# A change to a kernel

A Trainium2 kernel in Tile. Each change is traced through the code before it is run; then its result is given, and at the end why.

## The inputs

The reference program's inputs, by name, type and shape:

~~~text
L0_attn_x: float32 [2, 1024, 128]
L0_attn_Wg_w: float32 [128, 128]
L0_attn_Wg_b: float32 [128]
L0_attn_Wr_w: float32 [128, 128]
L0_attn_Wr_b: float32 [128]
L0_attn_Wk_w: float32 [128, 128]
L0_attn_Wk_b: float32 [128]
L0_attn_Wv_w: float32 [128, 128]
L0_attn_Wv_b: float32 [128]
L0_attn_Wo_w: float32 [128, 128]
L0_attn_Wo_b: float32 [128]
L0_attn_mg: float32 [128]
L0_attn_mr: float32 [128]
L0_attn_mk: float32 [128]
L0_attn_mv: float32 [128]
L0_attn_w: float32 [16, 8]
L0_attn_u: float32 [16, 8]
L0_ffn_Wqkv: float32 [6, 128, 3072]
L0_ffn_q_scale: float32 [6, 64]
L0_ffn_k_scale: float32 [6, 64]
L0_ffn_Wo: float32 [6, 1024, 128]
L0_ffn_ln_g: float32 [6, 128]
L0_ffn_ln_b: float32 [6, 128]
L0_ffn_W1: float32 [6, 128, 682]
L0_ffn_b1: float32 [6, 682]
L0_ffn_W2: float32 [6, 341, 128]
L0_ffn_b2: float32 [6, 128]
L0_c: float32 [2, 128]
L0_wmod: float32 [128, 768]
L1_attn_w_qkv: float32 [3072, 128]
L1_attn_w_out: float32 [128, 1024]
L1_attn_rel_bias: float32 [255, 16]
L1_ffn_gate_w: float32 [128, 8]
L1_ffn_w1: float32 [8, 128, 512]
L1_ffn_b1: float32 [8, 512]
L1_ffn_w2: float32 [8, 512, 128]
L1_ffn_b2: float32 [8, 128]
L1_c: float32 [2, 128]
L1_wmod: float32 [128, 768]
~~~

## The kernel

This version passes the check below. Parts that the changes do not touch are left out, as marked.

~~~python
from contextlib import ExitStack
import numpy as np
import concourse.bass as bass
import concourse.tile as tile
from concourse import mybir
F32 = mybir.dt.float32
AF = mybir.ActivationFunctionType
ALU = mybir.AluOpType
AX = mybir.AxisListType
PSUM = bass.MemoryType.PSUM
B, N, D = 2, 1024, 128
T = B * N
SEG = 512
NSEG = T // SEG
PER_B = N // SEG
TT = SEG // 128
# ... lines 17 to 19 left out
NP = H // 2
# ... lines 21 to 28 left out
G0, GD = 16, 8
E = 8
F1 = 512
NREL = 255
NKT = N // 128
# ... lines 34 to 40 stand in the diff
C_B2 = C_LNB + DEPTH
C_B1 = C_B2 + DEPTH
C_C0 = C_B1 + DEPTH * 6
C_C1 = C_C0 + B
C_EB1 = C_C1 + B
# ... lines 46 to 49 left out
NTT = N // 128
NCONST = K_TAB + 4 * NTT * DH
class WindowStep:
    def __init__(self, layer, seg, first):
        self.layer, self.seg, self.first, self.start = layer, seg, first, seg % PER_B == 0
# ... lines 55 to 59 left out
        self.step, self.t, self.before = step, t, before
class Net:
# ... lines 62 to 75 left out
    def psum(self, es, name, singles, doubles):
        self.ps1 = None
        if singles:
            self.ps1 = es.enter_context(
                self.tc.tile_pool(name=f"{name}_ps1", bufs=singles, space=PSUM)
            )
        if doubles:
            self.ps2 = es.enter_context(
                self.tc.tile_pool(name=f"{name}_ps2", bufs=doubles, space=PSUM)
# ... lines 85 to 96 left out
    def get(self, pool, shape, tag, bufs=None):
        self.n += 1
        return pool.tile(shape, F32, tag=tag, name=f"{tag}{self.n}", bufs=bufs)
    def col(self, i, rows=128):
        return self.cols[:rows, i : i + 1]
    def transposed(self, parts):
        ps = self.bank()
        for i, part in enumerate(parts):
# ... lines 105 to 107 left out
    def turn_table_loads(self):
        home = self.ctx.enter_context(
            self.tc.tile_pool(name="rel_turned", bufs=1, space=bass.MemoryType.DRAM)
        )
        self.rel = home.tile([H, 512], F32, tag="rel", name="rel_turned")
# ... lines 113 to 119 left out
        return self.get(pool, [128, H, DH], tag, bufs=bufs).rearrange("p h d -> p (h d)")
# ... lines 121 to 124 left out
    def modulation(self, which, wm, s):
        nc = self.nc
        ps = self.bank()
        for j in range(6):
            nc.tensor.matmul(
                ps[:, j * B : (j + 1) * B], wm[:, j * D : (j + 1) * D], s, start=True, stop=True
            )
        mod = self.const.tile([128, 6, B], F32, tag=f"mod{which}", name=f"mod{which}")
        nc.vector.tensor_copy(mod.rearrange("p j b -> p (j b)"), ps[:, : 6 * B])
# ... lines 134 to 136 left out
    def clamped_gates(self, mod):
        nc = self.nc
        for j in (2, 5):
            g = mod[:, j]
            size = self.small([128, B], "gsize")
# ... lines 142 to 144 left out
            sign = self.small([128, B], "gsign")
            nc.vector.tensor_scalar(sign, g, 0.0, 2.0, ALU.is_ge, ALU.mult)
            nc.vector.scalar_tensor_tensor(g, sign, -1.0, size, ALU.add, ALU.mult)
    def recurrence_loads(self):
# ... lines 149 to 166 left out
        self.load_attention(self.steps[0])
        return wm, self.load_modulation(1)
    def silu(self):
        nc = self.nc
        c = self.cols[:, C_C0 : C_C0 + 2 * B]
        s = self.small([128, 2 * B], "silu")
# ... lines 173 to 175 left out
    def recurrence_weights(self):
# ... lines 177 to 188 left out
        for w, m in ((self.w_now, mix), (self.w_old, rest)):
            nc.gpsimd.tensor_tensor(
                w, self.w_sq[:, :4], m.unsqueeze(2).to_broadcast([128, 4, D]), ALU.mult
# ... lines 192 to 197 left out
    def centred_by_two(self, out, blocks, mv, rstd, less):
        for i in range(TT):
            src = blocks[:, i * 128 : (i + 1) * 128]
            if i % 2 == 0:
                self.nc.vector.tensor_scalar(
                    out[:, i], src, mv[:, i, 0:1], rstd[:, i : i + 1], ALU.subtract, ALU.mult
                )
            else:
                self.nc.scalar.activation(
                    out[:, i], src, AF.Identity, bias=less[:, i : i + 1], scale=rstd[:, i : i + 1]
# ... lines 208 to 216 left out
    def rec_h(self, s, xn):
        b, i = s // PER_B, s % PER_B
        ps = self.transposed([xn[:, k] for k in range(TT)])
# ... lines 220 to 226 left out
    def rec_mixed(self, ps, j, s):
        b, i = s // PER_B, s % PER_B
# ... lines 229 to 232 left out
        else:
            mm(ps[:, 1:], old, h[:, : SEG - 1], start=False, stop=False)
            mm(ps[:, 0:1], old, h[:, N - 1 :], start=False, stop=True)
    def banks(self, n):
        if self.ps1 is not None:
            return [self.bank() for _ in range(n)]
        ps = self.two()
        return [ps[:, i] for i in range(n)]
    def rec_keys(self, s):
        ps = self.banks(2)
# ... lines 243 to 246 left out
        (ps,) = self.banks(1)
# ... lines 248 to 251 left out
        self.nc.scalar.activation(kv, ps, AF.Identity, bias=self.col(C_BK))
    def rec_values(self, s, ps=None):
# ... lines 254 to 257 left out
    def rec_scanned(self, s):
        nc = self.nc
        b, i = s // PER_B, s % PER_B
        ps = kv = self.rec_ps.pop(s)
# ... lines 262 to 265 left out
        if i < PER_B - 1:
# ... lines 267 to 270 left out
        (ps,) = self.banks(1)
# ... lines 272 to 276 left out
        (ps,) = self.banks(1)
        self.rec_mixed(ps, 0, s)
        g = self.gate[s] = self.get(self.work, [128, SEG], tag, bufs=bufs)
        self.nc.scalar.activation(g, ps, AF.Sigmoid, bias=self.col(C_BG))
    def mean_matrices(self):
        nc = self.nc
        heads = self.ident.rearrange("p (g c) -> p g c", c=GD)
        own = self.small([128, G0], "own_head")
        nc.vector.tensor_reduce(own, heads, AX.X, ALU.add)
        nc.vector.tensor_scalar(
            self.head_mean.rearrange("p (g c) -> p g c", c=GD),
            own.unsqueeze(2).to_broadcast([128, G0, GD]),
# ... lines 289 to 292 left out
        nc.vector.tensor_tensor(self.less_head, self.ident, self.head_mean, ALU.subtract)
# ... lines 294 to 298 left out
        (ps,) = self.banks(1)
        nc.tensor.matmul(ps, self.less_head, self.rw[s], start=True, stop=True)
# ... lines 301 to 304 left out
        (ps,) = self.banks(1)
        nc.tensor.matmul(ps, mean, self.kv[s], start=True, stop=True)
        nc.scalar.activation(ps, ps, AF.Ln, bias=self.eps)
        nc.scalar.activation(ps, ps, AF.Exp, scale=-0.5)
# ... lines 309 to 313 left out
    def rec_residual(self, s):
        nc = self.nc
        b = s // PER_B
        (ps,) = self.banks(1)
# ... lines 318 to 321 left out
        nc.scalar.activation(x, ps, AF.Identity, bias=self.out_bias[:, b : b + 1])
    def rec_out(self, s):
        nc = self.nc
        b = s // PER_B
        (ps,) = self.banks(1)
# ... lines 327 to 329 left out
    def first_centred(self, s):
        nc = self.nc
        b = s // PER_B
        (ps,) = self.banks(1)
        nc.tensor.matmul(ps, self.less_all, self.x1[s], start=True, stop=True)
        nc.scalar.activation(self.kv[s], ps, AF.Square)
        nc.scalar.mul(self.rw[s], ps, self.mod0[:, 4, b : b + 1])
    def first_deviation(self, s):
        self.deviation_of(s, self.all_mean.to_broadcast([128, 128]))
    def first_scaled(self, s, st=None):
        nc = self.nc
        b = s // PER_B
# ... lines 342 to 352 left out
    def opening(self, es, tiles):
        nc = self.nc
        first, own, other, late = 0, 1, PER_B, PER_B + 1
        zero, one, two = tiles[:3]
# ... lines 357 to 366 left out
        self.h = [px[:, b * N : (b + 1) * N] for b in range(B)]
        self.rec_moments(first)
        self.rec_moments(own)
        self.rec_deviations(first)
        normed = self.rec_centred(first)
        self.mod0 = self.modulation(0, wm0, silu[:, :B])
        self.rec_deviations(own)
        self.rec_h(first, normed)
        normed = self.rec_centred(own)
        self.rec_h(own, normed)
        self.rec_moments(other)
        self.rec_deviations(other)
# ... lines 379 to 413 left out
        self.steps[0].weights = self.loaded[0]
# ... lines 415 to 489 left out
    def plan_windows(self, es, depth=DEPTH):
        self.wp = es.enter_context(self.tc.tile_pool(name="win_w", bufs=1, side="left"))
        self.right = ExitStack()
        self.wp_right = self.right.enter_context(
            self.tc.tile_pool(name="win_w_right", bufs=1, side="right")
        )
        self.order = [b * PER_B + i for i in range(PER_B) for b in range(B)]
        self.rot = [None, None]
        self.steps = [
            WindowStep(layer, s, k == 0) for layer in range(depth) for k, s in enumerate(self.order)
        ]
# ... lines 501 to 507 left out
    def first_block(self):
        tc = self.tc
        with ExitStack() as es:
            self.work = es.enter_context(tc.tile_pool(name="win", bufs=2, side="left"))
            self.work_right = self.right.enter_context(
                tc.tile_pool(name="win_right", bufs=2, side="right")
            )
            self.x1, self.x2, self.inputs = {}, {}, {}
            tiles, at = [], {}
# ... lines 517 to 522 left out
            engines = {
# ... lines 524 to 535 left out
    def window_end(self, tiles):
        second, last = tiles[-2:]
# ... lines 538 to 541 left out
        for st in self.steps[-4:-2]:
# ... lines 543 to 596 left out
    def window_pipeline(self, tiles):
# ... lines 598 to 600 left out
        for n in range(len(tiles)):
            now, next_, after, third = (tile_at(n + i) for i in range(4))
            last, second, before = (tile_at(n - i) for i in range(1, 4))
# ... lines 604 to 701 left out
        ps = self.two()
# ... lines 703 to 718 left out
        st.weights, wv, self.wo = self.loaded
        ps = self.two()
# ... lines 721 to 760 left out
        st.y = self.inputs[st.layer, st.seg]
# ... lines 762 to 764 left out
        nc, work = self.nc, self.work_right
        before = None if st.start else self.step_of[st.layer, st.seg - 1]
# ... lines 767 to 774 left out
    def rotary(self, st, a):
        nc = self.nc
        if st.seg < PER_B:
            rot = self.rot[a] = self.get(self.work_right, [128, 2, TT, DH], f"rot{a}")
            t0 = (st.seg % PER_B) * TT
            half = DH // 2
            sc = self.scales[:, a, st.layer]
            for kind in range(2):
# ... lines 783 to 785 left out
                for lo, width, other in ((0, DH, 0),) if kind == 0 else ((0, half, half), (half, half, 0)):
                    nc.gpsimd.tensor_tensor(
                        rot[:, kind, :, lo : lo + width],
                        tab[:, :, lo : lo + width],
                        sc[:, other : other + width].unsqueeze(1).to_broadcast([128, TT, width]),
                        ALU.mult,
                    )
        st.rot[a] = self.rot[a]
    def projected(self, x, a, ps=None):
        self.n += 1
        if a == 0:
            x.qk, x.sq = [None, None], [None, None]
# ... lines 798 to 813 left out
    def rotated(self, x, a, ps):
# ... lines 815 to 818 left out
        dst = x.qk[a] = self.get(self.work_right, [128, H, DH], f"qk{a}", bufs=3)
        nc.vector.tensor_tensor(
            dst,
            ps.rearrange("p a (h d) -> p (a h) d", d=DH),
            cos.unsqueeze(1).to_broadcast([128, H, DH]),
# ... lines 824 to 826 left out
        nc.vector.tensor_tensor(
            x.turned,
            halves[:, :, ::-1],
            sin.rearrange("p (e d) -> p e d", e=2).unsqueeze(1).to_broadcast([128, H, 2, half]),
            ALU.mult,
        )
    def summed(self, x, a):
        self.nc.vector.tensor_reduce(x.ss[:, a], x.sq[a], AX.X, ALU.add)
    def added(self, x, a):
        self.nc.gpsimd.tensor_tensor(
            x.qk[a], x.qk[a], x.turned.rearrange("p h e d -> p h (e d)"), ALU.add
# ... lines 838 to 843 left out
    def scaled(self, x, a, engine):
        engine.tensor_tensor(
            x.qk[a], x.qk[a], x.inv[:, a].unsqueeze(2).to_broadcast([128, H, DH]), ALU.mult
# ... lines 847 to 854 left out
    def heads(self, x):
        nc = self.nc
        x.qT = self.get(self.work_right, [128, NP, 128], "qT", bufs=1)
        for a, dst in ((0, x.qT), (1, x.kT[:, :, WIN:])):
            ps = self.two()
            flat = x.qk[a].rearrange("p h d -> p (h d)")
# ... lines 861 to 872 left out
        ps = x.scores = self.two()
# ... lines 874 to 885 left out
    def biased(self, x):
        nc = self.nc
        m = K_MASK + (KEYS if x.step.start and x.t == 0 else 0)
        mask = self.fixed[:, m : m + KEYS].unsqueeze(1).to_broadcast([128, H, KEYS])
# ... lines 890 to 895 left out
    def less_maximum(self, x):
        self.nc.gpsimd.tensor_tensor(
            x.p, x.p, x.max.unsqueeze(2).to_broadcast([128, H, KEYS]), ALU.subtract
# ... lines 899 to 901 left out
    def normalized(self, x):
# ... lines 903 to 906 left out
        nc.gpsimd.tensor_tensor(
            x.p, x.p, den.unsqueeze(2).to_broadcast([128, H, KEYS]), ALU.mult
# ... lines 909 to 911 left out
        ps = self.two()
# ... lines 913 to 924 left out
    def mixed_tokens(self, x):
        nc = self.nc
        x.px = self.get(self.work, [128, 4, H, BLK], "px", bufs=1)
        pairs = x.mixed = [self.two() for _ in range(2)]
        for old in range(2):
            for blk in range(4):
                r = slice(blk * BLK, (blk + 1) * BLK)
                nc.tensor.matmul(
                    pairs[blk // 2][:, blk % 2].rearrange("p (h q) -> p h q", q=BLK),
# ... lines 934 to 972 left out
        ps = self.two()
# ... lines 974 to 977 left out
        st.xn = self.get(self.work, [128, TT, 128], "wn_xn", bufs=1)
# ... lines 979 to 981 left out
        st.rstd = self.rstd(st.moments)
        st.less = self.small([128, TT], "wn_less")
# ... lines 984 to 997 left out
        st.w1, st.w2 = self.glu_weights
        st.hn = self.get(self.work, [128, SEG], "xf", bufs=2)
        self.scaled_features(st.xn, st.hn, self.col(C_LNG + st.layer), self.col(C_LNB + st.layer))
        st.u = []
    def glu_hidden(self, st, j):
# ... lines 1003 to 1005 left out
        ps = self.two()
# ... lines 1007 to 1014 left out
        st.u.append(u)
    def glu_outputs(self, st):
        nc = self.nc
        ps = self.two()
        for j, (f0, fn) in enumerate(FF_CHUNKS):
# ... lines 1020 to 1025 left out
    def second_block_opened(self):
        nc, io, tc = self.nc, self.io, self.tc
        def pool(name, bufs):
            return self.right.enter_context(tc.tile_pool(name=name, bufs=bufs, side="right"))
        self.right = self.ctx.enter_context(ExitStack())
        self.mw, self.moe = pool("moe_w", 1), pool("moe", 2)
        self.pieces, self.routed, self.ew = [], {}, {}
        self.right = self.ctx.enter_context(ExitStack())
        self.aw, self.att = pool("att_w", 1), pool("att", 2)
# ... lines 1035 to 1038 left out
        self.ah = [self.get(self.att, [128, N], "ah") for _ in range(B)]
        self.aqk, self.av = {}, {}
        self.load_routing()
    def first_norms(self, i):
        self.norm_pieces(self.x2[i], self.ah[0][:, i * SEG : (i + 1) * SEG], 1, 0, 0)
# ... lines 1044 to 1047 left out
    def second_block(self):
        tc = self.tc
        ET = mybir.EngineType
        engines = {ET.PE, ET.DVE, ET.Activation}
        with ExitStack() as es:
            self.disp = es.enter_context(tc.tile_pool(name="dispatch", bufs=1, side="left"))
            self.homes = es.enter_context(
                tc.tile_pool(name="dispatch_dram", bufs=1, space=bass.MemoryType.DRAM)
            )
            self.dispatch_tables()
            self.choice, self.plan, self.share, self.gathered, self.early = {}, {}, {}, {}, {}
            self.heads_out = es.enter_context(tc.tile_pool(name="att_out", bufs=1, side="left"))
            with ExitStack() as at:
                self.psum(at, "two", 0, 4)
                work = at.enter_context(tc.tile_pool(name="att_left", bufs=2, side="left"))
                self.onehot = lambda: self.get(work, [128, N], "ap", bufs=6)
                with tc.manual_schedule(engines=engines):
                    self.attention(work)
            self.right.close()
            self.psum(es, "moe", 5, 0)
            self.rows = es.enter_context(tc.tile_pool(name="moe_rows", bufs=2, side="left"))
            rest = es.enter_context(tc.tile_pool(name="moe_rest", bufs=2, side="left"))
            self.psh = es.enter_context(tc.tile_pool(name="moe_psh", bufs=3, space=PSUM))
            self.onehot = lambda: self.get(rest, [128, N], "onehot", bufs=2)
            with tc.manual_schedule(engines=engines | {ET.SP}):
                self.experts(rest)
    def next_piece(self):
        if self.pieces:
            self.pieces.pop(0)()
    def attention(self, work):
        nc = self.nc
        tiles = [(b, c, t) for b in range(B) for c in range(NP) for t in range(NKT)]
        probs, turned = {}, {}
        qk, v = self.aqk, self.av
        oT = {}
        for n in range(len(tiles) + 3):
# ... lines 1084 to 1086 left out
            if n < len(tiles):
                b, c, t = tiles[n]
                scores = self.attention_scores(qk[b, c], t)
                if t >= NKT - 2:
                    self.attention_biased(qk[b, c], scores, t)
                negs = self.attention_maxima(scores)
            if before:
                second = self.attention_transposes(work, before[1], nc.vector.tensor_copy)
                turned[n - 2] = first, second
            if n < len(tiles):
                probs[n] = self.attention_probs(work, scores, negs)
            if last:
                lb, lc, lt = tiles[n - 3]
                if lc == 0 and lt == 0:
                    oT[lb] = self.get(self.heads_out, [128, NP, N], "aoT", bufs=1)
                self.attention_outputs(v[lb, lc], oT[lb], lc, lt, last)
            self.next_piece()
            if n >= len(tiles):
                self.next_piece()
            if last and lc == NP - 1 and lt % TT == TT - 1:
# ... lines 1107 to 1112 stand in the diff
                    qk[coming] = self.attention_qk(*coming)
                else:
                    v[coming] = self.attention_v(*coming)
            if n < len(tiles) and (b, c, t) == (0, NP - 3, 0):
                for i in range(PER_B):
                    self.norm_pieces(self.x2[PER_B + i], self.ah[1][:, i * SEG : (i + 1) * SEG], 1, 0, 1)
    def attention_qk(self, b, c):
        nc, h = self.nc, self.ah[b]
        out = []
        for a, tag in ((0, "aq"), (1, "ak")):
            ps = self.two_banks()
            for i in range(PER_B):
# ... lines 1125 to 1131 left out
            t = self.get(self.att, [128, N], tag)
# ... lines 1133 to 1137 left out
            out.append(t)
        return *out, [self.relative_bias(2 * c + par) for par in range(2)]
    def attention_v(self, b, c):
        nc, h = self.nc, self.ah[b]
        ps = self.two_banks()
# ... lines 1143 to 1150 left out
        v = self.get(self.att, [128, NKT, 128], "av")
        nc.scalar.copy(v.rearrange("p (a t) d -> p a (t d)", a=2), ps)
        return v
    def relative_bias(self, head):
        nc = self.nc
        t = self.get(self.att, [128, 3 * 128], "abias", bufs=4)
# ... lines 1157 to 1165 stand in the diff
        tok = slice(t * 128, (t + 1) * 128)
        scores = [self.two_banks() for _ in range(2)]
        for j in range(2):
            for par in range(2):
# ... lines 1170 to 1174 left out
    def attention_biased(self, qk, scores, t):
        f0, width = (128, 256) if t == NKT - 1 else (128, 128)
        for ps, bias in zip(scores, qk[2]):
            first = ps[:, 0, 0:width]
            self.nc.vector.tensor_tensor(first, first, bias[:, f0 : f0 + width][:, ::-1], ALU.add)
    def attention_maxima(self, scores):
        negs = []
        for ps in scores:
            neg = self.small([128, 1], "a_neg")
            self.nc.vector.tensor_reduce(neg, ps, AX.XY, ALU.max, negate=True)
            negs.append(neg)
        return negs
    def attention_probs(self, work, scores, negs):
        nc = self.nc
        probs = []
        for ps, neg in zip(scores, negs):
            p = self.get(work, [128, N], "ap", bufs=6)
# ... lines 1192 to 1197 left out
            probs.append(p)
# ... lines 1199 to 1201 left out
        ps = self.two_banks()
# ... lines 1203 to 1218 left out
    def attention_projected(self, seg, oT):
        nc = self.nc
        b, i = seg // PER_B, seg % PER_B
        ps = self.bank()
# ... lines 1223 to 1226 left out
        self.x3 = self.get(self.stream, [128, SEG], "x", bufs=NSEG + 1)
        nc.vector.scalar_tensor_tensor(self.x3, ps, self.mod1[:, 2, b : b + 1], self.x2[seg], ALU.mult, ALU.add)
    def norm_pieces(self, src, out, scale, bias, b, keep=None, home=None):
        nc, mod, st = self.nc, self.mod1, {}
        def tokens():
            ps = self.transposed([src[:, i * 128 : (i + 1) * 128] for i in range(TT)])
            xn = st["xn"] = keep if keep is not None else self.get(self.moe, [128, TT, 128], "ln_xn", bufs=2)
            nc.scalar.copy(xn.rearrange("p i d -> p (i d)"), ps)
        def moments():
            mv = st["mv"] = self.small([128, TT, 2], "ln_mv")
            for i in range(TT):
                one = self.small([128, 6], "ln_st")
                nc.vector.bn_stats(one, st["xn"][:, i])
                nc.vector.bn_aggr(mv[:, i], one)
        def centred():
            rstd = self.small([128, TT], "ln_rstd")
            nc.scalar.activation(rstd, st["mv"][:, :, 1], AF.Ln, bias=self.eps)
            nc.scalar.activation(rstd, rstd, AF.Exp, scale=-0.5)
            less = self.small([128, TT], "ln_less")
            nc.gpsimd.tensor_tensor(less, st["mv"][:, :, 0], rstd, ALU.mult)
            nc.gpsimd.tensor_scalar(less, less, -1.0, 1.0, ALU.mult, ALU.mult)
            xc = st["xc"] = self.get(self.moe, [128, TT, 128], "ln_xc", bufs=2)
            for i in range(TT):
                nc.scalar.activation(
                    xc[:, i],
                    st["xn"][:, i],
                    AF.Identity,
                    bias=less[:, i : i + 1],
# ... lines 1255 to 1261 stand in the diff
                out, ps, AF.Identity, bias=mod[:, bias, b : b + 1], scale=mod[:, scale, b : b + 1]
            )
        self.pieces += [tokens, moments, centred, scaled]
    def load_routing(self):
# ... lines 1266 to 1270 left out
    def spread_gates(self):
        nc = self.nc
        self.gates = self.get(self.mw, [128, B, D], "gates")
        for b in range(B):
            ps = self.bank()
            nc.tensor.matmul(
                ps[:, :D],
                self.mod1[:, 5, b : b + 1].to_broadcast([128, 128]),
# ... lines 1279 to 1283 left out
    def dispatch_tables(self):
        nc, io = self.nc, self.io
        self.count = self.get(self.disp, [128, 128], "count")
# ... lines 1287 to 1289 left out
        self.firsts = self.get(self.disp, [128, ROWS + 1], "firsts")
        nc.gpsimd.iota(
            self.firsts, [[128, ROWS + 1]], base=0, channel_multiplier=0, allow_small_or_imprecise_dtypes=True
        )
        self.pair = self.get(self.disp, [128, 2 * NKT], "pair")
        nc.gpsimd.iota(
            self.pair, [[128, 2 * NKT]], base=1, channel_multiplier=1, allow_small_or_imprecise_dtypes=True
        )
        self.spare = self.get(self.disp, [128, ROWS], "spare")
        nc.gpsimd.iota(
            self.spare,
            [[128, ROWS]],
            base=2 * N + 1,
# ... lines 1303 to 1305 left out
        self.ones = self.get(self.disp, [128, 128], "ones")
        nc.gpsimd.memset(self.ones, 1.0)
        self.earlier = self.get(self.disp, [128, 128], "earlier")
        nc.vector.tensor_scalar(self.earlier, self.count, self.pair[:, 0:1], 0.0, ALU.subtract, ALU.is_ge)
        def home(name, shape):
            return self.homes.tile(shape, F32, tag=name, name=name)
        self.table = home("expert_rows", [E, 128, EW])
# ... lines 1313 to 1315 left out
                out=self.table[e, :, F1 : 2 * F1].rearrange("p (c d) -> p c d", d=D),
                in_=io["ew2"][e].rearrange("(c p) d -> p c d", p=128),
            )
        nc.sync.dma_start(
# ... lines 1320 to 1351 stand in the diff
        def moments():
            nc.vector.tensor_copy(tokens.rearrange("p i d -> p (i d)"), st["ps"])
            mv = st["mv"] = self.small([128, TT, 2], "ln_mv")
            for i in range(TT):
                one = self.small([128, 6], "ln_st")
                nc.vector.bn_stats(one, tokens[:, i])
                nc.vector.bn_aggr(mv[:, i], one)
        def deviations():
            rstd = st["rstd"] = self.small([128, TT], "ln_rstd")
            nc.scalar.activation(rstd, st["mv"][:, :, 1], AF.Ln, bias=self.eps)
            nc.scalar.activation(rstd, rstd, AF.Exp, scale=-0.5)
        def centred():
            rstd, less = st["rstd"], self.small([128, TT], "ln_less")
            nc.vector.scalar_tensor_tensor(less, st["mv"][:, :, 0], -1.0, rstd, ALU.mult, ALU.mult)
            xc = st["xc"] = self.get(self.moe, [128, TT, 128], "ln_xc", bufs=2)
            for i in range(TT):
# ... lines 1368 to 1374 stand in the diff
        return dict(turned=turned, moments=moments, deviations=deviations, centred=centred, scaled=scaled)
    def dispatch(self, b):
        nc, st = self.nc, {}
        sel, cw = self.choice[b]
        pool = self.disp
        def get(shape, name, dtype=F32):
            self.n += 1
            return pool.tile(shape, dtype, tag=name, name=f"{name}{self.n}", bufs=1)
        def summed():
# ... lines 1384 to 1387 left out
        def counted():
            ps = st["ps"] = self.bank()
            flat = [x.rearrange("p t e -> p (t e)") for x in (sel, st["upto"])]
            nc.tensor.matmul(ps[:, : NKT * E], self.earlier, flat[0], start=True, stop=False)
# ... lines 1392 to 1396 left out
        def placed():
            ps = st["ps"]
            over = get([128, E, NKT], "over")
            nc.vector.tensor_tensor(
                over,
                ps[:, NKT * E : NKT * E + E].unsqueeze(2).to_broadcast([128, E, NKT]),
                self.firsts[:, :NKT].unsqueeze(1).to_broadcast([128, E, NKT]),
# ... lines 1404 to 1409 left out
            nc.vector.tensor_tensor(below, tri, used.unsqueeze(1).to_broadcast([128, E, E]), ALU.mult)
            first = get([128, E], "first")
            nc.vector.tensor_reduce(first, below, AX.X, ALU.add)
            own = st["own"] = get([128, NKT, E], "own")
            nc.vector.scalar_tensor_tensor(
                own,
                first.unsqueeze(1).to_broadcast([128, NKT, E]),
# ... lines 1417 to 1419 left out
                ALU.add,
            )
            nc.vector.tensor_tensor(own, own, sel, ALU.mult)
            slot = st["slot"] = get([128, 2, NKT], "slot")
# ... lines 1424 to 1429 stand in the diff
            nc.vector.tensor_tensor(
                done,
                end.unsqueeze(1).to_broadcast([128, ROWS, E]),
                self.count[:, :ROWS].unsqueeze(2).to_broadcast([128, ROWS, E]),
                ALU.is_le,
            )
            ended = get([128, ROWS], "ended")
            nc.vector.tensor_reduce(ended, done, AX.X, ALU.add)
# ... lines 1438 to 1443 stand in the diff
            nc.vector.tensor_tensor(
                past,
                slot.unsqueeze(2).to_broadcast([128, 2 * NKT, ROWS + 1]),
                self.firsts.unsqueeze(1).to_broadcast([128, 2 * NKT, ROWS + 1]),
                ALU.is_ge,
            )
            row = get([128, 2 * NKT], "row")
            nc.vector.tensor_reduce(row, past[:, :, 1:], AX.X, ALU.add)
            place = st["place"] = get([128, 2 * NKT], "place")
            nc.vector.scalar_tensor_tensor(place, row, -128.0, slot, ALU.mult, ALU.add)
            ids = st["ids"] = get([128, 2 * NKT, ROWS], "ids")
            nc.vector.tensor_tensor(ids, past[:, :, :ROWS], past[:, :, 1:], ALU.subtract)
            pair = self.pair.unsqueeze(2).to_broadcast([128, 2 * NKT, ROWS])
            nc.vector.tensor_tensor(ids, ids, pair, ALU.mult)
        def hot(c):
            h = self.onehot().rearrange("p (t f) -> p t f", f=128)
            nc.vector.tensor_tensor(
                h,
                st["place"][:, c * NKT : (c + 1) * NKT].unsqueeze(2).to_broadcast([128, NKT, 128]),
                self.count.unsqueeze(1).to_broadcast([128, NKT, 128]),
# ... lines 1464 to 1466 left out
        def listed():
            ps = st["list"] = self.bank()
            for i in range(2 * NKT):
                nc.tensor.matmul(
                    ps[:, :ROWS],
                    st["hot", i // NKT][:, i % NKT],
                    st["ids"][:, i],
                    start=i == 0,
                    stop=i == 2 * NKT - 1,
# ... lines 1476 to 1492 stand in the diff
            nc.vector.tensor_tensor(
                own, own, slot[:, 1].unsqueeze(2).to_broadcast([128, NKT, E]), ALU.is_equal
            )
            nc.vector.tensor_tensor(own, own, cw, ALU.mult)
            nc.vector.tensor_reduce(share[:, 1], own, AX.X, ALU.add)
            nc.vector.tensor_tensor(own, cw, own, ALU.subtract)
            nc.vector.tensor_reduce(share[:, 0], own, AX.X, ALU.add)
            self.share[b] = share
        return dict(
# ... lines 1502 to 1507 stand in the diff
            listed=listed,
            numbered=numbered,
            shared=shared,
        )
    def routing(self, h, sel, cw):
        nc, work = self.nc, self.moe
# ... lines 1514 to 1525 left out
        def chosen():
            other = lg.unsqueeze(2).to_broadcast([128, TT, E, E])
            own = lg.unsqueeze(3).to_broadcast([128, TT, E, E])
            above = self.get(work, [128, TT, E, E], "above", bufs=1)
            nc.vector.tensor_tensor(above, other, own, ALU.is_gt)
            same = self.get(work, [128, TT, E, E], "same", bufs=1)
            nc.vector.tensor_tensor(same, other, own, ALU.is_equal)
            tri = self.fixed[:, K_TRI : K_TRI + E * E].unsqueeze(1).to_broadcast([128, TT, E * E])
# ... lines 1534 to 1538 left out
        def exponentials():
            mx = self.small([128, TT], "r_max")
            nc.vector.tensor_reduce(mx, lg, AX.X, ALU.max)
            nc.vector.tensor_tensor(cw, lg, mx.unsqueeze(2).to_broadcast([128, TT, E]), ALU.subtract)
            nc.scalar.activation(cw, cw, AF.Exp)
        def weights():
# ... lines 1545 to 1548 left out
            nc.vector.tensor_tensor(cw, cw, den.unsqueeze(2).to_broadcast([128, TT, E]), ALU.mult)
# ... lines 1550 to 1552 left out
        st = {}
# ... lines 1554 to 1564 left out
    def experts(self, work):
        order = [(b, j) for b in range(B) for j in range(ROWS)]
        feats, hidden, weights = {}, {}, dict(self.early)
        gathered, loads = self.gathered, len(self.early)
        norm, route = self.late
        slots = self.dispatch(1)
        steps = self.late_steps(work, norm, route, slots)
# ... lines 1572 to 1578 stand in the diff
                feats[n] = self.row_features(work, order[n][0], gathered.pop(order[n]))
            if 0 <= n - 2 < len(order):
                hidden[n - 2] = self.row_hidden(work, feats.pop(n - 2), weights[n - 2])
            if 0 <= n - 4 < len(order):
# ... lines 1583 to 1591 stand in the diff
    def late_steps(self, work, norm, route, slots):
        steps = {}
        def at(n, *what):
            steps.setdefault(n, []).extend(what)
        at(0, norm["turned"])
        at(1, norm["moments"])
        at(2, norm["deviations"])
        at(4, norm["centred"])
        at(5, norm["scaled"])
# ... lines 1601 to 1611 stand in the diff
        at(26, route["weights"], slots["shared"])
        for i in range(PER_B):
            acc = self.routed[PER_B + i][1] = self.get(work, [128, TT, D], "acc1", bufs=PER_B)
            turned, biases = self.bias_pieces(self.choice[1][1][:, i * TT : (i + 1) * TT], acc)
            at(27 + 3 * i, turned)
            at(28 + 3 * i, biases)
            at(29 + 3 * i, lambda i=i: self.token_base(work, PER_B + i))
        pairs = {}
        def load(t):
            pairs[t] = self.pairs_loaded(work, 0, t)
        for t in range(NKT):
            at(36 + t // 2, lambda t=t: load(t))
# ... lines 1624 to 1640 stand in the diff
            engines={mybir.EngineType.SP},
            min_val=0,
            max_val=E - 1,
            skip_runtime_bounds_check_because="the expert is clamped",
        )
        w = self.get(work, [128, EW], "row_w", bufs=bufs)
        nc.sync.dma_start(out=w, in_=self.table[bass.ds(e, 1)].rearrange("o p c -> (o p) c"))
        return w
    def row_features(self, work, b, x):
        nc = self.nc
        ps = self.bank()
# ... lines 1652 to 1660 left out
        ps = self.psh.tile([128, 512], F32, tag="hid", name=f"hid{self.n}")
# ... lines 1662 to 1674 left out
    def row_outputs(self, work, b, j, hid, w):
        nc = self.nc
        ps = self.bank()
        for c in range(F1 // 128):
            nc.tensor.matmul(
                ps[:, :D],
                hid[:, c],
                w[:, F1 + c * D : F1 + (c + 1) * D],
# ... lines 1683 to 1696 stand in the diff
        gate = self.gates[:, seg // PER_B].unsqueeze(1).to_broadcast([128, TT, D])
        nc.vector.tensor_tensor(acc, acc, gate, ALU.mult)
        nc.vector.tensor_tensor(acc, acc, tokens, ALU.add)
# ... lines 1700 to 1713 stand in the diff
        seg, i = b * PER_B + t // TT, t % TT
        acc = self.routed[seg][1]
        for c in range(2):
            nc.vector.scalar_tensor_tensor(
# ... lines 1718 to 1729 left out
def _shape_consts():
    f = np.float32
    c = np.zeros((128, NCONST), f)
# ... lines 1733 to 1743 left out
    t = np.arange(N, dtype=f)
# ... lines 1745 to 1747 left out
    power = ((t - f(N // 2)) / f(WIN // 2)).astype(f)
# ... lines 1749 to 1757 left out
def _layout(v):
# ... lines 1759 to 1763 left out
    b1 = np.zeros((DEPTH, 2, 3 * 128), z)
# ... lines 1765 to 1798 left out
def kernel(**inputs):
# ... lines 1800 to 1813 left out
    return r.results[0]["out_0"].reshape(B, N, D)
~~~

## The check

Each version is built for the chip and then run in the instruction-level simulator with its race detector on. The run must end, and the outputs must be finite and agree with the reference within bounds. A version can fail by a data race, a semaphore race, a deadlock, NaN or inf, wrong values, a read of memory that it has not written, or a refusal by the build. The simulator fills memory that was never written with NaN and refuses most reads of bytes that still belong to an earlier tile. Tile gives a tile its slot at its first write; tiles of one tag take their slots in the order in which the code first writes them, while other ready work may be reordered; a deadlock over slots is found when the kernel is built.

## Change 1, to the kernel above

~~~diff
--- before.py
+++ after.py
@@ -34,7 +34,6 @@
 NEG = -3e38
 ROWS = 2 * NKT + E - 1
 EW = 2 * F1 + F1 // 128
-GATHER = 13
 C_MG, C_MR, C_MK, C_MV, C_BG, C_BR, C_BK, C_BV, C_BO, C_W, C_U = range(11)
 C_LNG = 11
 C_LNB = C_LNG + DEPTH
@@ -1107,6 +1106,10 @@
                 seg = lb * PER_B + lt // TT
                 self.attention_projected(seg, oT[lb])
                 self.expert_tokens(seg)
+            if n == 1:
+                self.biases_less(qk[0, 0])
+            if n < len(tiles) and t == 6 and n + NKT - t < len(tiles):
+                self.biases_less(qk[tiles[n + NKT - t][:2]])
             if n < len(tiles) and t in (3, 5) and n + NKT - t < len(tiles):
                 coming = tiles[n + NKT - t][:2]
                 if t == 3:
@@ -1157,9 +1160,12 @@
         nc.sync.dma_start(
             out=t, in_=bass.AP(self.rel.tensor, head * 512 + 1, [[1, 128], [1, 3 * 128]])
         )
-        r = self.get(self.att, [128, 3 * 128], "abiasr", bufs=4)
-        nc.gpsimd.tensor_tensor(r, t, t[:, 0:1].to_broadcast([128, 384]), ALU.subtract)
-        return r
+        return t
+    def biases_less(self, qk):
+        for i, t in enumerate(qk[2]):
+            r = self.get(self.att, [128, 3 * 128], "abiasr", bufs=4)
+            self.nc.gpsimd.tensor_tensor(r, t, t[:, 0:1].to_broadcast([128, 384]), ALU.subtract)
+            qk[2][i] = r
     def attention_scores(self, qk, t):
         nc = self.nc
         q, k, _ = qk
@@ -1255,7 +1261,7 @@
                     scale=rstd[:, i : i + 1],
                 )
             if home is not None:
-                nc.sync.dma_start(out=home, in_=xc)
+                self.centred[home] = xc
         def scaled():
             ps = self.transposed([st["xc"][:, i] for i in range(TT)])
             nc.scalar.activation(
@@ -1320,32 +1326,40 @@
             out=self.table[:, :, 2 * F1 :].rearrange("e p c -> p e c"),
             in_=self.cols[:, C_EB1 : C_EB1 + E * 4].rearrange("p (e c) -> p e c", e=E),
         )
-        self.centred_rows = [home(f"centred{b}", [N, D]) for b in range(B)]
-        self.puts = [[], []]
+        self.slot_rows = [home(f"slot_rows{b}", [ROWS * 128, D]) for b in range(B)]
+        zeros = self.disp.tile([128, ROWS, D], F32, tag="slots0_0", name="zeros", bufs=1)
+        nc.gpsimd.memset(zeros, 0.0)
+        for rows in self.slot_rows:
+            nc.sync.dma_start(
+                out=rows.rearrange("(j p) d -> p j d", p=128),
+                in_=zeros,
+            )
+        self.puts, self.sends, self.centred = [[], []], [[], []], {}
         self.pair_rows = [home(f"outputs{b}", [2 * N + ROWS * 128, D]) for b in range(B)]
     def expert_tokens(self, seg):
         b, i = seg // PER_B, seg % PER_B
         tokens = self.get(self.moe, [128, TT, D], "x_tok", bufs=NSEG)
         h = self.get(self.moe, [128, SEG], "mh", bufs=1)
-        rows = self.centred_rows[b][i * SEG : (i + 1) * SEG].rearrange("(i p) d -> p i d", p=128)
         if i == 0:
             self.choice[b] = [self.get(self.disp, [128, NKT, E], f"{n}{b}") for n in ("sel", "cw")]
         sel, cw = (c[:, i * TT : (i + 1) * TT] for c in self.choice[b])
         route = self.routing(h, sel, cw)
         self.routed[seg] = [tokens, None]
         if seg == NSEG - 1:
-            self.late = self.late_norm(self.x3, h, b, tokens, rows), route
+            self.late = self.late_norm(self.x3, h, b, tokens), route
             return
-        self.norm_pieces(self.x3, h, 4, 3, b, keep=tokens, home=rows)
+        self.norm_pieces(self.x3, h, 4, 3, b, keep=tokens, home=(b, i))
         self.pieces += [route[k] for k in ("logits", "exponentials", "chosen", "weights")]
         if b == 0:
             acc = self.routed[seg][1] = self.get(self.moe, [128, TT, D], "macc", bufs=PER_B)
             self.pieces += self.bias_pieces(cw, acc)
         if b == 0 and i == PER_B - 1:
             steps = self.dispatch(b)
-            order = "summed counted placed split hot0 hot1 listed numbered shared".split()
-            self.pieces += [steps[k] for k in order] + [self.first_rows]
-    def late_norm(self, src, out, b, tokens, rows):
+            self.pieces += [steps[k] for k in ("summed", "counted", "placed")]
+            self.pieces += [lambda i=i: steps["sent"](i) for i in range(2 * NKT)]
+            self.pieces += [steps[k] for k in "split hot0 hot1 listed numbered shared".split()]
+            self.pieces.append(self.first_rows)
+    def late_norm(self, src, out, b, tokens):
         nc, mod, st = self.nc, self.mod1, {}
         def turned():
             st["ps"] = self.transposed([src[:, i * 128 : (i + 1) * 128] for i in range(TT)])
@@ -1368,7 +1382,7 @@
                 nc.vector.tensor_scalar(
                     xc[:, i], tokens[:, i], rstd[:, i : i + 1], less[:, i : i + 1], ALU.mult, ALU.add
                 )
-            nc.sync.dma_start(out=rows, in_=xc)
+            self.centred[b, PER_B - 1] = xc
         def scaled():
             ps = self.transposed([st["xc"][:, i] for i in range(TT)])
             nc.vector.tensor_scalar(out, ps, mod[:, 4, b : b + 1], mod[:, 3, b : b + 1], ALU.mult, ALU.add)
@@ -1424,6 +1438,8 @@
             nc.vector.tensor_reduce(slot[:, 1], own, AX.X, ALU.max)
             nc.vector.tensor_reduce(slot[:, 0], own, AX.X, ALU.add)
             nc.vector.tensor_tensor(slot[:, 0], slot[:, 0], slot[:, 1], ALU.subtract)
+            index = st["index"] = get([128, 2, NKT], f"index{b}", mybir.dt.uint32)
+            nc.vector.tensor_copy(index, slot)
             end = get([128, E], "end")
             nc.vector.tensor_tensor(end, first, used, ALU.add)
             done = get([128, ROWS, E], "done")
@@ -1438,6 +1454,15 @@
             expert = get([128, ROWS], f"expert{b}", mybir.dt.int32)
             nc.vector.tensor_scalar(expert, ended, E - 1.0, None, ALU.min)
             st["expert"] = expert
+        def sent(i):
+            c, t = i % 2, i // 2
+            put = nc.gpsimd.indirect_dma_start(
+                self.slot_rows[b],
+                bass.IndirectOffsetOnAxis(st["index"][:, c, t : t + 1], axis=0),
+                self.centred[b, t // TT][:, t % TT],
+                None,
+            )
+            self.put(self.sends[b], put)
         def split():
             slot = st["slot"].rearrange("p c t -> p (c t)")
             past = get([128, 2 * NKT, ROWS + 1], "past")
@@ -1476,17 +1501,11 @@
                 )
         def numbered():
             ps = st["list"][:, :ROWS]
-            pair = get([128, ROWS], "pairs")
-            nc.vector.tensor_scalar(pair, ps, -1.0, 0.0, ALU.add, ALU.max)
-            second = get([128, ROWS], "second")
-            nc.vector.tensor_scalar(second, pair, float(N), float(N), ALU.is_ge, ALU.mult)
-            tokens = get([128, ROWS], f"tokens{b}", mybir.dt.uint32)
-            nc.vector.tensor_tensor(tokens, pair, second, ALU.subtract)
             spare = get([128, ROWS], "spares")
             nc.vector.scalar_tensor_tensor(spare, ps, 0.5, self.spare, ALU.is_lt, ALU.mult)
             homes = get([128, ROWS], f"homes{b}", mybir.dt.uint32)
             nc.vector.scalar_tensor_tensor(homes, ps, -1.0, spare, ALU.add, ALU.add)
-            self.plan[b] = st["expert"], tokens, homes
+            self.plan[b] = st["expert"], homes
         def shared():
             own, slot = st["own"], st["slot"]
             share = get([128, 2, NKT], f"share{b}")
@@ -1502,6 +1521,7 @@
             summed=summed,
             counted=counted,
             placed=placed,
+            sent=sent,
             split=split,
             hot0=lambda: hot(0),
             hot1=lambda: hot(1),
@@ -1572,7 +1592,7 @@
         while self.pieces:
             self.next_piece()
         for n in range(len(order) + 4):
-            while loads < min(len(order), n + 8) and order[loads][0] in self.plan:
+            while loads < min(len(order), n + 10) and order[loads][0] in self.plan:
                 weights[loads] = self.row_weights(self.rows, *order[loads])
                 loads += 1
             if n < len(order):
@@ -1583,9 +1603,6 @@
                 self.row_outputs(work, *order[n - 4], hidden.pop(n - 4), weights.pop(n - 4))
             for step in steps.get(n, ()):
                 step()
-            j = n - GATHER
-            if 0 <= j < ROWS:
-                gathered[1, j] = self.slots_gathered(self.rows, 1, j, 20)
         loaded = [self.pairs_loaded(work, 1, t) for t in range(NKT)]
         for t in range(NKT):
             self.token_sums(work, 1, t, loaded[t])
@@ -1601,11 +1618,13 @@
         at(6, route["logits"])
         at(7, route["chosen"], slots["summed"])
         at(8, slots["counted"])
-        at(9, slots["placed"], slots["split"])
-        at(10, slots["hot0"])
-        at(11, slots["hot1"])
-        at(12, slots["listed"])
-        at(13, slots["numbered"])
+        at(9, slots["placed"], *(lambda i=i: slots["sent"](i) for i in range(2 * NKT)))
+        at(11, slots["split"])
+        at(12, slots["hot0"])
+        at(13, slots["hot1"])
+        at(14, slots["listed"])
+        at(15, slots["numbered"])
+        at(21, lambda: self.rows_loaded(work, 1, 0, 6), lambda: self.rows_loaded(work, 1, 6, ROWS))
         for i in range(PER_B):
             at(16 + i, lambda i=i: self.token_base(work, i))
         at(24, route["exponentials"])
@@ -1624,17 +1643,29 @@
             at(40 + t // 2, lambda t=t: self.token_sums(work, 0, t, pairs[t]))
         return steps
     def first_rows(self):
-        for j in range(ROWS):
-            self.gathered[0, j] = self.slots_gathered(self.disp, 0, j)
+        self.rows_loaded(self.disp, 0, 0, ROWS)
         for j in range(2):
             self.early[j] = self.row_weights(self.disp, 0, j, 2)
-    def slots_gathered(self, work, b, j, bufs=ROWS):
-        x = self.get(work, [128, D], "slots", bufs=bufs)
-        self.nc.gpsimd.indirect_dma_start(
-            x, None, self.centred_rows[b], bass.IndirectOffsetOnAxis(self.plan[b][1][:, j : j + 1], axis=0)
-        )
-        return x
-    def row_weights(self, work, b, j, bufs=8):
+    def rows_loaded(self, pool, b, j0, j1):
+        self.n += 1
+        x = pool.tile([128, j1 - j0, D], F32, tag=f"slots{b}_{j0}", name=f"slots{self.n}", bufs=1)
+        rows = self.slot_rows[b][j0 * 128 : j1 * 128].rearrange("(j p) d -> p j d", p=128)
+        self.after(self.nc.sync.dma_start(out=x, in_=rows), self.sends[b])
+        for j in range(j0, j1):
+            self.gathered[b, j] = x[:, j - j0]
+    def put(self, earlier, put):
+        for other in earlier:
+            self.tc.declare_no_dep(put.ins, other.ins, reason="their places differ")
+        earlier.append(put)
+    def after(self, load, puts):
+        for put in puts:
+            self.tc.add_manual_dep(
+                load.ins,
+                put.ins.name,
+                mybir.DependencyInfo(mybir.DependencyClass.Sync, mybir.DependencyReason.DATA),
+                reason="reads what all put",
+            )
+    def row_weights(self, work, b, j, bufs=10):
         nc = self.nc
         e = nc.values_load(
             self.plan[b][0][0:1, j : j + 1],
@@ -1683,14 +1714,12 @@
                 start=(c == 0),
                 stop=(c == F1 // 128 - 1),
             )
-        y = self.get(work, [128, D], "row_y", bufs=12)
+        y = self.get(work, [128, D], "row_y", bufs=24)
         nc.vector.tensor_tensor(y, ps[:, :D], self.gates[:, b], ALU.mult)
         put = nc.gpsimd.indirect_dma_start(
-            self.pair_rows[b], bass.IndirectOffsetOnAxis(self.plan[b][2][:, j : j + 1], axis=0), y, None
-        )
-        for other in self.puts[b]:
-            self.tc.declare_no_dep(put.ins, other.ins, reason="slots have homes of their own")
-        self.puts[b].append(put)
+            self.pair_rows[b], bass.IndirectOffsetOnAxis(self.plan[b][1][:, j : j + 1], axis=0), y, None
+        )
+        self.put(self.puts[b], put)
     def token_base(self, work, seg):
         nc = self.nc
         tokens, acc = self.routed[seg]
@@ -1700,14 +1729,7 @@
     def pairs_loaded(self, work, b, t):
         y = self.get(work, [128, 2, D], "pair_y", bufs=NKT)
         rows = self.pair_rows[b][: 2 * N].rearrange("(c t p) d -> t p c d", c=2, p=128)
-        load = self.nc.sync.dma_start(out=y, in_=rows[t])
-        for put in self.puts[b]:
-            self.tc.add_manual_dep(
-                load.ins,
-                put.ins.name,
-                mybir.DependencyInfo(mybir.DependencyClass.Sync, mybir.DependencyReason.DATA),
-                reason="reads what all rows put",
-            )
+        self.after(self.nc.sync.dma_start(out=y, in_=rows[t]), self.puts[b])
         return y
     def token_sums(self, work, b, t, y):
         nc = self.nc
~~~

### Trace

**Step 1. The hunks in order.**
- `GATHER` is removed, along with its use in `experts`.
- `attention` calls `biases_less` at `n == 1` and at `t == 6`. `relative_bias` now returns the raw tile `t`, and `biases_less` writes tag "abiasr" (4 slots) and stores it in `qk[2][i]`.
- `norm_pieces` and `late_norm` store `xc` (tag "ln_xc", 2 slots) in `self.centred` instead of writing it to DRAM.
- `dispatch_tables` gains DRAM tiles `slot_rows` of [ROWS*128, D], zero-filled from `zeros` (tag "slots0_0" in `disp`), plus `sends`.
- `expert_tokens` queues 16 `sent` pieces. `dispatch` gains the uint32 `index` and `sent`, and drops `tokens`.
- `self.plan[b]` becomes a pair, so `plan[b][1]` is now `homes`.
- In `experts` the weight lookahead goes from n+8 to n+10, "row_w" from 8 to 10 slots, and "row_y" from 12 to 24.
- `late_steps` moves `split` through `numbered` to 11–15, and puts two `rows_loaded` calls at 21.
- `slots_gathered` (a gpsimd DMA) is replaced by `rows_loaded` (an `nc.sync` DMA). `put` and `after` factor out the dependency code.

**Step 2. Biases.** Is a subtracted bias in place before `attention_biased` reads `qk[2]`? The read needs `t >= NKT - 2`, that is t = 6 or 7 with NKT = 8. Chunk (0,0) is subtracted at n = 1. For a later chunk, `attention_qk` is called at t = 3 of the chunk before, and `biases_less(qk[tiles[n + 8 - 6][:2]])` at t = 6. The first read is eight tiles after that. `attention_qk` returns a tuple whose third member is a list, so `qk[2][i] = r` is legal. Two heads per chunk on 4 slots leave two chunks live. Closed.

**Step 3. Lifetime of `xc`.** Tag "ln_xc" has two slots. Does a later `xc` overwrite a tile that `sent` has yet to read? The pieces form one first-in queue: segment 0, segment 1, then `summed`, `counted`, `placed`, 16 × `sent`, and only later segment 2. `xc` of (1,0) takes the slot of (0,0), and its first write comes after the sends in code order. The late `xc` (1,1), at step 4, takes the slot of (0,1). For batch 1, `sent` at step 9 reads `self.centred[1, 0]` and `[1, 1]`, both stored by then. Closed.

**Step 4. `sent` indices.** i runs 0..15, with c = i % 2 and t = i // 2. At i = 0: c = 0, t = 0, segment 0, column 0. At i = 9: c = 1, t = 4, `centred[b, 1][:, 0]`. At i = 15: c = 1, t = 7, `centred[b, 1][:, 3]`. `index` is a per-partition [128, 1] column, written by `tensor_copy(index, slot)` in `placed`, before `sent`. ROWS = 2*8 + 8 - 1 = 23, so the table has 2944 rows. Slots no send fills hold zeros. Closed.

**Step 5. Order of zeros, sends and loads.** `declare_no_dep` covers only pairs of sends. `after` adds a Sync dependency from each load to every send. Whether a second send still carries its own edge to the zero fill depends on unseen builder history. The fill is issued before attention. Nothing printed shows a failure.

**Step 6. "slots0_0".** `zeros` and the batch 0 tile both have shape [128, 23, 128] under one tag with one slot. The first is last read by the two fill DMAs, well before `first_rows`. Closed.

**Step 7. Space.** Per partition: `rows` loses 20 × 512 B and gains 2 weight tiles of 1028 × 4 B. `rest` gains 23 × 512 B for slots and 12 × 512 B for "row_y". The net is about +16 KiB. The total cannot be formed, so it stays open.

**Step 8. The SP queue in `experts`.** This block runs under `tc.manual_schedule(engines=engines | {ET.SP})`, so PE and SP are scheduled as the code writes them. `rows_loaded` for batch 1 used to be a gpsimd gather; now it queues on SP among the `row_weights` loads. Can it sit behind a weight load that waits for something later?

Trips of the loop:
- n = 0: loads up to index 9. With `early` holding loads 0 and 1, loads 2..9 take 8 of the 10 slots.
- n = 14, 15: index 23 belongs to batch 1, and `1 in self.plan` is false until `numbered` at step 15, which runs after that trip's loads.
- n = 16: `loads < 26`, so loads 23, 24, 25.
- n = 21: `loads < 31`, so load 30. The trip's steps then run: `self.rows_loaded(work, 1, 0, 6)` and `(1, 6, 23)`.

SP order at the end of trip 21 is therefore: load 30, rows 0–5, rows 6–22.

**Step 9. What load 30 waits for.** With 10 slots under "row_w", load 30 reuses the slot of load 20 (also true if `early` were empty, as the distance is 10). Its last reader is `row_outputs`, whose matmuls read `w[:, F1 + c * D : ...]`. `self.row_outputs(work, *order[n - 4], ...)` handles 20 at n = 24. So load 30 cannot start before PE has run trip 24.

The Trainium skill's DMA page says that DMA engines do not wait on semaphores; the wait sits on the issuing sequencer before dispatch. So SP stalls at load 30 and the two row loads behind it are not issued.

**Step 10. Who needs the row loads.** order[23] = (1, 0), since ROWS = 23. At n = 23 the code runs `feats[n] = self.row_features(work, order[n][0], gathered.pop(order[n]))`. The pop succeeds in Python, because step 21 filled `gathered[1, 0]`. On the machine it reads tile "slots1_0", filled by the rows 0–5 DMA. `row_features` starts with `ps = self.bank()`; the rest of its body is left out, but its result feeds `row_hidden` two trips later on PE, so PE work depends on it.

The cycle: PE's work on row 23 (trip 23, features; at the latest its hidden product at trip 25) needs the row DMA. The row DMA is behind load 30 on SP. Load 30 needs `row_outputs` of 20 at trip 24, behind trip 23's features on PE.

**Step 11. Does any slack break it?** Had the features involved no PE work, trip 24 could go ahead; but a PSUM bank taken at the start is filled by TensorE alone for matmul or transpose work, so PE takes part. Would a free slot remain for load 30? At trip 21, loads 21..30 already fill ten slots, and load 20 still has its outputs ahead. None is free. Even load 29 (trip 20) waits for outputs of 19, which come at n = 23 after the features of that same trip.

The later SP loads are a contrast: `pairs_loaded` at 36 sits behind load 45, which waits for outputs of 35 at trip 39, while `token_sums` comes at 40. That one is safe; a lead of four trips suffices. The first of the row loads has a lead of two.

**Step 12. Remaining places.** `plan[b][1]` is read as `homes` in `row_outputs` and `plan[b][0]` as `expert` in `row_weights`; both match the new pair. Each "row_y" put waits for nothing on SP. Nothing more is found.

**Step 13. Weighing.** The cycle PE trip 23 → row DMA → SP load 30 → PE trip 24 holds on every schedule that keeps PE and SP in written order. The open space sum is only possible. The forecast is that the build reports a slot deadlock over "row_w" against the batch 1 row loads.

Verdict before the run: it deadlocks (chance of passing: 10 in 100).

### Result

The version deadlocked.

~~~text
DeadlockException: Deadlock detected!
Tile row_w5398_28220 (needed by I-28221, InstDMACopy from kernel.py::1678) is waiting for a slot of tag 'row_w' of pool 'moe_rows' (bufs=10); all of that tag's slots are held by row_w5319_27892, row_w5326_27921, row_w5337_27959, row_w5345_27990, row_w5368_28090, row_w5369_28095, row_w5370_28100, row_w5377_28131, row_w5384_28162, row_w5391_28191.
If the tiles on a line above must be live at the same time, raise bufs= for their tag or give some of them another tag.
  line 1833, in kernel: with tile.TileContext(nc) as tc:
~~~

## Trying a fix

Steps 8 to 11 found it: `row_w5398_28220`, likely load 30, finds all ten slots of `row_w` held, `row_w5319_27892` likely being load 20. The repair must put both `rows_loaded` calls behind a load freed before trip 23, if `n + 10`, ten slots and the row loads on SP in written order are kept; step 18 leaves a trip between, where 19 leaves none.

~~~diff
--- before.py
+++ after.py
@@ -1625,5 +1625,5 @@
         at(14, slots["listed"])
         at(15, slots["numbered"])
-        at(21, lambda: self.rows_loaded(work, 1, 0, 6), lambda: self.rows_loaded(work, 1, 6, ROWS))
+        at(18, lambda: self.rows_loaded(work, 1, 0, 6), lambda: self.rows_loaded(work, 1, 6, ROWS))
         for i in range(PER_B):
             at(16 + i, lambda i=i: self.token_base(work, i))
~~~

At step 18 the row loads stand behind load 27, which waits for `row_outputs` of 17 at trip 21; row 23 is read at trip 23. The sends come from step 9 and wait for nothing queued behind the row loads. Both tags have one slot each and no earlier tile, so no slot count changes. The deadlock may have hidden a fault in the order of zeros, sends and loads, which the printed lines cannot settle. Chance of passing: 80 in 100.

The patched version passed the check.

The pass confirms that moving both `rows_loaded` calls breaks the cycle; the patched version was not run on a chip. The patch cures the fault and keeps `n + 10` and ten slots; it gives up three trips of lead over the sends. "likely load 30" and "likely being load 20" are false, though hedged: names 5368 to 5370 fit loads 23 to 25 of trip 16, so the waiter is load 29, the oldest holder load 19. "The repair must put both `rows_loaded` calls" earlier is also too strict: only the first call is in the cycle. Rows 6 to 22 are first read at trip 29, and load 30, in front of the second call at step 21, gets its slot after trip 24.

## Why change 1 failed

The rule is that work moved onto a queue kept in written order inherits every wait written before it. With `n + 10`, trip 20 issues load 29, which needs load 19's slot. `row_outputs` of 19 frees it in trip 23, written after that trip's `row_features` of row 23. Row 23 lies in the tile that the first `nc.sync` row load of step 21 fills, behind load 29 on SP.

At step 18 the load in front is 27, which needs the slot of load 17, whose outputs stand in trip 21, before row 23 is read. Load 29 is then written behind the row loads.

The kernel before the change let weight loads wait too (`n + 8` on 8 slots), but its gathers ran on `nc.gpsimd`, so no gather stood behind them on SP. The cycle follows from the code; the message names only the slot.

On a chip. The build stops while the instructions are being ordered, so no program exists and nothing reaches a chip.

The trace in hindsight. The forecast was right and the cycle of step 10 was reached, one load too late.

Step 9, "SP stalls at load 30": earlier loads stall too but are freed, and the first to stall for good is load 29 at trip 20. Step 11 mentions that load, but its "loads 21..30 already fill ten slots" is false: loads 19 to 28 hold them. Step 13, "SP load 30 → PE trip 24", should read load 29 and trip 23.

Step 10 rested on the left-out body of `row_features`, and step 8 on an assumed meaning of `manual_schedule`. The patched version keeps the pools, the zero fill and the sends, so its pass settles step 7's space and step 5's ordering as far as the check goes.

To carry over. When a load moves onto a queue that issues prefetches in written order, take the prefetches written before it, of which the nearest is the tightest when slots are freed in order. Find the slot that each reuses, and check that this slot's last reader neither needs the moved load nor is held behind work that needs it.
